# A change to a kernel

A Trainium2 kernel in raw Bass. Each change is traced through the code before it is run; then its result is given, and at the end why.

## The inputs

From the reference program:

~~~python
kernel_name = 'mk_xattn_ffn_d1_seqx_r4_b9a22c'
~~~

The reference program's inputs, by name, type and shape:

~~~text
x: float32 [4, 512, 512]
ctx_1024: float32 [4, 512, 256]
L0_xattn_Wq: float32 [512, 512]
L0_xattn_bq: float32 [512]
L0_xattn_Wk: float32 [256, 512]
L0_xattn_bk: float32 [512]
L0_xattn_Wv: float32 [256, 512]
L0_xattn_bv: float32 [512]
L0_xattn_Wkv_dca: float32 [256, 1024]
L0_xattn_bkv_dca: float32 [1024]
L0_xattn_qn_w: float32 [32]
L0_xattn_qn_b: float32 [32]
L0_xattn_kn_w: float32 [32]
L0_xattn_kn_b: float32 [32]
L0_xattn_kn_dca_w: float32 [32]
L0_xattn_kn_dca_b: float32 [32]
L0_xattn_Wo: float32 [512, 512]
L0_xattn_bo: float32 [512]
L0_ffn_lut: float32 [16]
L0_ffn_gate_idx: int32 [1376, 512]
L0_ffn_up_idx: int32 [1376, 512]
L0_ffn_down_idx: int32 [512, 1376]
~~~

## The kernel

This version passes the check below. Parts that the changes do not touch are left out, as marked.

~~~python
from contextlib import ExitStack
import concourse.bass as bass
from concourse import mybir
# ... lines 4 to 10 stand in the diff
P = 128
B, S, D = 4, 512, 512
KD = 256
H, HD = 16, 32
DCA = 16
INTER = 1376
NLUT = 16
T = S // P
KQ, KC = D // P, KD // P
G = H * HD // P
HG = P // HD
HALF = H // 2
NU = 2 * T
NS = T * H // 2
NR = 2 * G * T
# ... lines 26 to 40 stand in the diff
PRODUCTS = ([("gate_up", i) for i in range(0, 5)] + [("down", 0, 0), ("down", 0, 2)]
            + [("gate_up", i) for i in range(5, 9)] + [("down", 1, 0), ("down", 1, 2)]
            + [("gate_up", i) for i in range(9, IT)] + [("down", 2, 0), ("down", 2, 2)])
FFN_SLOT = dict(zip([1, 3, 5, 7, 9] + [S_ONE + m for m in (2, 5, 8, 11, 14, 17, 20, 22, 25, 27)] + [S_SHIFT, S_SHIFT + 1], PRODUCTS))
# ... lines 45 to 51 stand in the diff
TURN_AT = {4: 0, 5: 1, 10: 2, 11: 3}
def nth(batch, per, k):
    base, ahead = batch
    return base * per + (ahead * per + k)
def xattn_ffn(nc, A, out):
    nc.disable_value_cache = True
    ctx = ExitStack()
    with ctx:
        def sb(name, shape, dt):
            return ctx.enter_context(nc.sbuf_tensor(name, shape, dt))
        wf_hi = sb("wf_hi", [P, WCOLS], F16)
        wf_lo = sb("wf_lo", [P, WCOLS], F16)
        wq = [sb(f"wq{i}", [P, KQ, D], F16) for i in range(2)]
        wk = [sb(f"wk{i}", [P, KC, D], F16) for i in range(2)]
        wv = [sb(f"wv{i}", [P, KC, D], F16) for i in range(2)]
        wd = [sb(f"wd{i}", [P, KC, 2 * D], F16) for i in range(2)]
        wo = [sb(f"wo{i}", [P, G, D], F16) for i in range(2)]
        b16 = {n: sb("b16_" + n, [P, D], F16) for n in ("q", "k", "d", "o")}
# ... lines 70 to 83 stand in the diff
        xvar = sb("xvar", [P, 2, 2], F32)
        xrstd = sb("xrstd", [P, 2, 2], F32)
        hvar = sb("hvar", [P, 2, H], F32)
        hrstd = sb("hrstd", [P, 2, H], F32)
        nmax = sb("nmax", [P, 2, T, H], F32)
# ... lines 89 to 96 stand in the diff
            a = at[0]
            at[0] += n
            assert at[0] <= words, at[0]
            return arena[:, a:a + n]
        def tiles16(n):
            return [cut(n * S // 2).bitcast(F16).rearrange("p (k s) -> p k s", k=n) for _ in range(2)]
        xs = [cut(D) for _ in range(2)]
        blk = [cut(H * 96 // 2).bitcast(F16).rearrange("p (h c) -> p h c", h=H) for _ in range(2)]
# ... lines 105 to 112 left out
        a_end = at[0]
        sd = arena[:, a_p:a_p + T * H * DCA].rearrange("p (r k) -> p r k", k=DCA)
        at[0] = a_p
        cT = tiles16(KC)
        c0 = {n: [cut(KC * P // 2).bitcast(F16).rearrange("p (k s) -> p k s", k=KC) for _ in range(2)] for n in "md"}
        at[0] = a_end - KQ * S
        xT2 = tiles16(KQ)
        assert at[0] == a_end
        kT = cut(H * S // 2).bitcast(F16).rearrange("p (h s) -> p h s", h=H)
        xT = tiles16(KQ)
        a_x = at[0]
        x2 = cut(T * D).rearrange("p (t n) -> p t n", t=T)
        a_h = at[0]
# ... lines 126 to 132 stand in the diff
        st_kv = [cut(KC * D) for _ in range(2)]
        st_o = cut(G * D)
        at[0] = a_stage + 6144
        st_d = cut(KC * 2 * D)
        assert at[0] <= a_end - KQ * S
        pat = [blk[i].rearrange("p h c -> p (h c)")[:, 0:HALF * HD].rearrange("p (h c) -> p h c", h=HALF) for i in range(2)]
# ... lines 139 to 166 stand in the diff
            def row(name, lo, hi):
                return A[name][lo:hi].rearrange("(o n) -> o n", o=1)
            def load_x(batch, t, src):
                sp.dma_start(xs[t % 2], src).then_inc(s[f"x_in{t % 2}"], 16)
            flat = A["x"].rearrange("b s n -> (b s n)")
# ... lines 172 to 189 stand in the diff
                sp.dma_start(lnw[key][DCA:P, :], row(name, 0, HD).to_broadcast([P - DCA, HD])).then_inc(s["small_in"], 16)
            for key, name in (("kw0", "kn_dca_w"), ("kb0", "kn_dca_b")):
                sp.dma_start(lnw[key][0:DCA, :], row(name, 0, HD).to_broadcast([DCA, HD])).then_inc(s["small_in"], 16)
            sp.dma_start(st_d.rearrange("p (k n) -> p k n", k=KC),
# ... lines 194 to 221 stand in the diff
                    sp.wait_ge(s["out_stored"], sp.snap(b * (16 * T)))
                sp.dma_start(x2, A["x"][bass.ds(b, 1)].rearrange("a (t p) n -> p (a t) n", p=P)).then_inc(s["res_in"], 16)
            def store(b, static):
                val = (lambda v: v) if static else sp.snap
                for t in range(T):
                    dst = tile_of(flat_out, val(xaddr(b, 0, t)))
                    sp.wait_ge(s["down_evac"], val(b * (3 * T) + (2 * T + t + 1)))
                    sp.dma_start(dst, x2[:, t, :]).then_inc(s["out_stored"], 16)
            def batch(b, first):
                val = (lambda v: v) if first else sp.snap
                src = [tile_of(flat, val(xaddr(b, 1, t))) for t in range(T)]
                if not first:
                    sp.wait_ge(s["hsum_set"], val(b * NU + NU))
# ... lines 235 to 251 left out
        def _(pool):
# ... lines 253 to 257 left out
            def link(ins):
                n[0] += 1
                ins.then_inc(s["pool_chain"], 1)
                pool.wait_ge(s["pool_chain"], n[0])
            pool.memset(mhalf[:, :], -0.5).then_inc(s["ident_set"], 1)
            link(pool.memset(ident[:, :], 0.0))
            pool.affine_select(out=ident[:, :], in_=ident[:, :], compare_op=ALU.not_equal, fill=1.0, base=0,
                               pattern=[[-1, P]], channel_multiplier=1).then_inc(s["ident_set"], 1)
            link(pool.memset(ident_h[:, :], 0.0))
            pool.affine_select(out=ident_h[:, :], in_=ident_h[:, :], compare_op=ALU.not_equal, fill=1.0, base=0,
                               pattern=[[-1, P]], channel_multiplier=1).then_inc(s["ident_set"], 1)
            pool.memset(ones[:, :], 1.0 / 64)
            link(pool.memset(ones_m[:, :], 1.0 / 64))
            link(pool.memset(ones_d[:, :], 0.0))
            pool.memset(ones_m[:, 0:DCA], 0.0)
            pool.memset(ones_d[:, 0:DCA], 1.0 / 64).then_inc(s["ident_set"], 1)
            link(pool.memset(pat[0], 0.0))
            link(pool.memset(pat[1], 0.0))
            for j in range(HALF):
                for i in range(2):
# ... lines 278 to 299 stand in the diff
                    m = rows(it)
                    pool.wait_ge(s["h_set"], nth(f, IT, it + 1))
                    take_wait()
                    pool.tensor_scalar(hT[0][0:m, it % RING, :], sg[it % 2][0:m, :], 1.0, 0.0, ALU.mult, ALU.add)\
                        .then_inc(s["h_hi"], 1)
            def norm(kind, t, bt):
                i = t % 2
                pool.wait_ge(s[f"var{kind}"], nth(bt, T, t + 1))
                pool.tensor_tensor(xrstd[:, kind - 1, i:i + 1], xvar[:, kind - 1, i:i + 1], mhalf[:, 0:1],
                                   ALU.pow).then_inc(s[f"rstd{kind}"], 1)
            def bias(b_):
                if b_ in "kd":
                    pool.wait_ge(s["b_cent"], "kd".index(b_) + 1)
# ... lines 313 to 316 left out
                pool.tensor_tensor(b16[b_][64:P, :], st_b[b_][64:P, :], b16[b_][64:P, :], ALU.subtract).then_inc(s["bias_set"], 1)
                pool.wait_ge(s["bias_set"], "qkdo".index(b_) + 1)
            def split_context(bt):
                pool.wait_ge(s["cT_lo"], nth(bt, 1, 1))
                take_wait()
                for i in range(2):
                    pool.memset(c0["m"][i], 0.0)
                    last = pool.memset(c0["d"][i], 0.0)
# ... lines 325 to 327 left out
                for i in range(2):
                    pool.tensor_scalar(c0["m"][i][:, :, DCA:P], cT[i][:, :, DCA:P], 1.0, 0.0, ALU.mult, ALU.add)
                    last = pool.tensor_scalar(c0["d"][i][:, :, 0:DCA], cT[i][:, :, 0:DCA], 1.0, 0.0, ALU.mult, ALU.add)
# ... lines 331 to 334 left out
            def core(a, before, between, nxt, prev):
                def rstd(u):
                    pool.wait_ge(s["hvar_set"], nth(a, NU, u + 1))
                    pool.tensor_tensor(hrstd[:, u % 2, :], hvar[:, u % 2, :], mhalf[:, :], ALU.pow).then_inc(s["hrstd_set"], 1)
                def scale(u):
                    w, bb = ((lnw["qw"], lnw["qb"]) if u < T else (lnw["kw0"], lnw["kb0"]) if u == T
                             else (lnw["kw"], lnw["kb"]))
                    v3 = heads(qn[u % 2])
                    pool.wait_ge(s["qc_set"], nth(a, NU, u + 1))
                    pool.tensor_tensor(v3, v3, w[:, :].unsqueeze(1).to_broadcast([P, H, HD]), ALU.mult).then_inc(s["mul_set"], 1)
                    pool.wait_ge(s["mul_set"], nth(a, NU, u + 1))
                    pool.tensor_tensor(v3, v3, bb[:, :].unsqueeze(1).to_broadcast([P, H, HD]), ALU.add).then_inc(s["qn_set"], 1)
                rstd(0)
                if prev is not None:
                    tail(prev)
                else:
                    for b_ in "kdo":
                        bias(b_)
                for u in range(NU + 2):
                    before(u)
                    if u + 1 < NU:
                        rstd(u + 1)
                    if u < NU:
                        scale(u)
                    if u == 0:
                        split_context(a)
                    between(u)
                for slot in range(S_ONE, S_TWO):
                    before(slot)
                    between(slot)
                for n_ in range(G * T):
                    if nxt is not None and n_ in NORM_AT:
# ... lines 367 to 378 stand in the diff
            core((B - 1, 0), nothing, ffn_of((B - 2, 0)), None, (B - 2, 0))
            tail((B - 1, 0))
            for piece in FFN:
# ... lines 382 to 408 stand in the diff
                    m = rows(it)
                    act.wait_ge(s["gate_done"], nth(f, IT, it + 1))
                    if it >= 2:
                        act.wait_ge(s["h_lo"], nth(f, IT, it - 1))
                    act.activation(sg[it % 2][0:m, :], ps[0:m, FB, :], ACT.Tanh, scale=0.5 / WS).then_inc(s["tanh_set"], 1)
            def turn(kind, t, bt):
                act.wait_ge(s[f"ps{kind}"], nth(bt, T, t + 1))
                bank = LB[kind - 1][t]
                act.activation((xT if kind == 1 else xT2)[0][:, :, t * P:(t + 1) * P],
                               ps[:, bank, :].rearrange("p (k s) -> p k s", k=KQ), ACT.Copy).then_inc(s[f"hi{kind}"], 1)
            def context_hi(bt):
                act.wait_ge(s["ctx_in"], nth(bt, 16, 16))
                act.activation(cT[0].rearrange("p k s -> p (k s)"), ctx_raw, ACT.Copy).then_inc(s["cT_hi"], 1)
# ... lines 422 to 429 left out
            def core(a, between, nxt, prev):
# ... lines 431 to 433 left out
                def block_hi(u):
# ... lines 435 to 437 left out
                    src = heads(qn[u % 2])
# ... lines 439 to 442 left out
                def block_out(u):
                    act.wait_ge(s["blk_ps"], nth(a, 2 * NU, 2 * u + 1))
                    dst = qT if u < T else kT
# ... lines 446 to 464 left out
                for m in range(NS):
                    t, p = divmod(m, H // 2)
                    act.wait_ge(s["max_set"], nth(a, NS, m + 1))
                    for j in range(2):
                        h = 2 * p + j
                        sc = ps[:, SC + 2 * (m % 3) + j, DCA:S]
                        last = act.activation(sc, sc, ACT.Exp, bias=nmax[:, 0, t, h:h + 1], accum_out=den[:, 0, t, h:h + 1])
# ... lines 472 to 483 left out
                for half in range(2):
                    last = act.activation(qT[96:P, half * HALF, :], ps16(AB)[96:P, half * S:(half + 1) * S], ACT.Copy)
# ... lines 486 to 510 left out
            act.wait_ge(s["w_cent"], 2)
            act.activation(fl(wk[0]), st_kv[0], ACT.Copy, scale=WS)
            act.activation(fl(wv[0]), st_kv[1], ACT.Copy, scale=WS).then_inc(s["w_hi"], 1)
            square((0, 0), 0)
            square((0, 0), 1)
            act.wait_ge(s["w_cent"], 3)
            act.activation(fl(wd[0]), st_d, ACT.Copy, scale=WS).then_inc(s["w_hi"], 1)
            act.wait_ge(s["wo_in"], 16)
            act.activation(fl(wo[0]), st_o, ACT.Copy, scale=WS).then_inc(s["w_hi"], 1)
            act.wait_ge(s["pat_ps"], 2)
            for t in range(T):
                for half in range(2):
# ... lines 523 to 531 stand in the diff
            core((B - 1, 0), ffn_of((B - 2, 0)), None, (B - 2, 0))
            tail((B - 1, 0))
            for piece in FFN:
                ffn((B - 1, 0), piece)
        @block.vector
        def _(dve):
            n = [0]
            def take_wait():
                dve.memset(idle[:, 0:1], 0.0)
            def link(ins):
                n[0] += 1
                ins.then_inc(s["dve_chain"], 1)
                dve.wait_ge(s["dve_chain"], n[0])
            def centre(v):
                r = v.shape[1]
# ... lines 547 to 583 stand in the diff
                dve.tensor_tensor(hT[1][0:m, it % RING, :], sg[it % 2][0:m, :], hT[0][0:m, it % RING, :], ALU.subtract)\
                   .then_inc(s["h_lo"], 1)
            def ffn(f, piece):
                if piece[0] == "gate_up":
                    it = piece[1]
                    m = rows(it)
                    g = sg[it % 2][0:m, :]
                    dve.wait_ge(s["tanh_set"], nth(f, IT, it + 1))
                    dve.scalar_tensor_tensor(out=g, in0=g, scalar=1.0, in1=ps[0:m, FB, :], op0=ALU.add, op1=ALU.mult)\
                       .then_inc(s["gate_used"], 1)
                    dve.wait_ge(s["gate_used"], nth(f, IT, it + 1))
                    dve.wait_ge(s["up_done"], nth(f, IT, it + 1))
                    dve.scalar_tensor_tensor(out=g, in0=g, scalar=0.5 / (WS * WS), in1=ps[0:m, FB + 1, :], op0=ALU.mult,
                                             op1=ALU.mult).then_inc(s["h_set"], 1)
                elif piece[0] == "low":
                    ffn_low(f, piece[1])
                else:
                    _, grp, t0 = piece
# ... lines 602 to 607 left out
            def norm(kind, t, bt):
                i, kk = t % 2, kind - 1
                src, dst = (xs[i], xs[i]) if kind == 1 else (x2[:, t, :], ln2[t])
                if kind == 1:
                    dve.wait_ge(s[f"x_in{i}"], nth(bt, 8 * T, 16 * (t // 2 + 1)))
                else:
                    dve.wait_ge(s["x2_set"], nth(bt, T, t + 1))
                if t >= 2:
                    dve.wait_ge(s[f"xn{kind}"], nth(bt, T, t - 1))
                dve.bn_stats(stat[:, kk, i, :], src).then_inc(s[f"stat{kind}"], 1)
                dve.wait_ge(s[f"stat{kind}"], nth(bt, T, t + 1))
                take_wait()
                dve.bn_aggr(mv[:, kk, i, :], stat[:, kk, i, :]).then_inc(s[f"mean{kind}"], 1)
                dve.wait_ge(s[f"mean{kind}"], nth(bt, T, t + 1))
                dve.tensor_scalar(xvar[:, kk, i:i + 1], mv[:, kk, i, 1:2], EPS_X, None, ALU.add).then_inc(s[f"var{kind}"], 1)
                dve.wait_ge(s[f"rstd{kind}"], nth(bt, T, t + 1))
                dve.tensor_scalar(dst, src, mv[:, kk, i, 0:1], xrstd[:, kk, i:i + 1], ALU.subtract, ALU.mult)\
                   .then_inc(s[f"xn{kind}"], 1)
            def turn(kind, t, bt):
                dve.wait_ge(s[f"hi{kind}"], nth(bt, T, t + 1))
                cols = slice(t * P, (t + 1) * P)
# ... lines 629 to 663 left out
            def core(a, between, nxt, prev):
                def block_lo(u):
                    dve.wait_ge(s["blk_hi"], nth(a, NU, u + 1))
                    o = blk[u % 2]
                    c_0 = 2 * HD if u < T else HD
                    dve.tensor_tensor(o[:, :, c_0:c_0 + HD], heads(qn[u % 2]), o[:, :, 0:HD], ALU.subtract).then_inc(s["blk_set"], 1)
                def block_out(u):
                    dve.wait_ge(s["blk_ps"], nth(a, 2 * NU, 2 * u + 2))
                    dst = qT if u < T else kT
# ... lines 673 to 712 left out
                for w in range(2):
                    last = dve.tensor_copy(caug[:, :, :, w, 0], shift[:, w, :, :])
                last.then_inc(s["c_hi"], 1)
                dve.wait_ge(s["c_hi"], nth(a, 1, 1))
                for w in range(2):
                    last = dve.tensor_tensor(caug[:, :, :, w, 1], shift[:, w, :, :], caug[:, :, :, w, 0], ALU.subtract)
# ... lines 719 to 727 left out
                for n_ in range(G * T):
# ... lines 729 to 734 left out
                            turn(1, TURN_AT[n_], nxt)
                    between(S_TWO + n_)
                attn_lo(G - 1)
            fl = lambda a: a[:, :, :].rearrange("p k n -> p (k n)")
            def low(dst, src, hi):
                return dve.scalar_tensor_tensor(out=dst, in0=src, scalar=WS, in1=hi, op0=ALU.mult, op1=ALU.subtract)
            def bias(b_):
# ... lines 742 to 747 stand in the diff
            dve.wait_ge(s["wq_in"], 16)
            centre(heads(st_q)).then_inc(s["w_cent"], 1)
            n_small = 4 + 2 + 4 + 2 + 2
            dve.wait_ge(s["small_in"], 16 * n_small)
            dve.wait_ge(s["w_cent"], 1)
            link(centre(heads(st_b["q"])))
            bias("q")
            turn(1, 0, (0, 0))
            turn(1, 1, (0, 0))
            dve.wait_ge(s["w_hi"], 1)
            low(fl(wq[1]), st_q, fl(wq[0])).then_inc(s["w_lo"], 1)
# ... lines 759 to 762 left out
            dve.wait_ge(s["wkv_in"], 32)
            centre(heads(st_kv[0])).then_inc(s["w_cent"], 1)
            dve.wait_ge(s["wd_in"], 16)
            dk = st_d.rearrange("p (k n) -> p k n", k=KC)
            dve.wait_ge(s["w_cent"], 2)
            link(centre(heads(dk[:, 0, 0:D])))
            centre(heads(dk[:, 1, 0:D])).then_inc(s["w_cent"], 1)
            dve.wait_ge(s["w_cent"], 3)
            for b_ in "kd":
                last = centre(heads(st_b[b_]))
                last.then_inc(s["b_cent"], 1)
# ... lines 774 to 784 stand in the diff
            low(fl(wv[1]), st_kv[1], fl(wv[0])).then_inc(s["w_lo"], 1)
            normalise((0, 0), 0)
            dve.wait_ge(s["w_hi"], 3)
            low(fl(wd[1]), st_d, fl(wd[0])).then_inc(s["w_lo"], 1)
# ... lines 789 to 796 stand in the diff
            core((B - 1, 0), ffn_of((B - 2, 0)), None, (B - 2, 0))
            tail((B - 1, 0))
            tail_end((B - 1, 0))
            for piece in FFN:
                ffn((B - 1, 0), piece)
        @block.tensor
        def _(pe):
            pe.wait_ge(s["pat_set"], 1)
            pe.wait_ge(s["ident_set"], 4)
            for i in range(2):
                for j in range(HALF):
                    last = pe.transpose(ps16(TB + i)[96:P, j * P:(j + 1) * P], pat[i][:, j, :], ident_h[:, :])
                last.then_inc(s["pat_ps"], 1)
            def product(dst, terms, wait=None):
# ... lines 811 to 816 left out
                for i, (l, r) in enumerate(todo):
                    last = pe.matmul(dst, l, r, start=(i == 0), stop=(i == len(todo) - 1))
                return last
            both = lambda f: [f(0), f(1)]
            def ffn(f, piece):
                wf = (wf_hi, wf_lo)
                if piece[0] == "gate_up":
                    it = piece[1]
                    m = rows(it)
                    if it == 0:
# ... lines 827 to 837 stand in the diff
                    lo, hi = DOWN[grp]
                    if t0 == 0:
                        pe.wait_ge(s["h_lo"], nth(f, IT, hi))
                        pe.wait_ge(s["h_set"], nth(f, IT, (5, 9, IT)[grp]))
                    for t in (t0, t0 + 1):
                        if t >= 2 and grp < 2:
# ... lines 844 to 851 stand in the diff
                pe.wait_ge(s[f"xn{kind}"], nth(bt, T, t + 1))
                if t >= 2 and kind == 1:
                    pe.wait_ge(s["lo1"], nth(bt, T, t - 1))
                for k in range(KQ):
                    last = pe.transpose(ps[:, bank, k * P:(k + 1) * P], src[:, k * P:(k + 1) * P], ident[:, :])
                last.then_inc(s[f"ps{kind}"], 1)
            def tail(b):
                pe.wait_ge(s["aT_lo"], nth(b, G, G))
# ... lines 860 to 868 left out
            def core(a, between, nxt, prev):
                def project(u):
                    t = u % T
                    cols = slice(t * P, (t + 1) * P)
# ... lines 873 to 898 left out
                def transpose_blocks(u):
                    pe.wait_ge(s["blk_set"], nth(a, NU, u + 1))
                    for half in range(2):
                        if u:
                            pe.wait_ge(s["blk_act" if half == 0 else "blk_dve"], nth(a, NU, u))
                        for j in range(HALF):
                            last = pe.transpose(ps16(TB + half)[0:96, j * P:(j + 1) * P], blk[u % 2][:, half * HALF + j, :], ident_h[:, :])
# ... lines 906 to 921 left out
                for m in range(NS):
# ... lines 923 to 925 left out
                    for j in range(2):
                        h = 2 * p + j
                        last = pe.matmul(ps[:, SC + 2 * (m % 3) + j, :], qT[0:96, h, t * P:(t + 1) * P], kT[0:96, h, :], start=True, stop=True)
# ... lines 929 to 934 left out
                for half in range(2):
                    for t in range(T):
                        last = pe.transpose(ps16(AB)[96:P, half * S + t * P:half * S + (t + 1) * P],
# ... lines 938 to 941 left out
                def scores_t(n_):
# ... lines 943 to 945 left out
                    for p in range(2):
# ... lines 947 to 949 left out
                        for j in range(2):
                            h = g * HG + 2 * p + j
                            last = pe.matmul(ps[:, SC + 2 * (r % 2) + j, :], kT[:, h, kt * P:(kt + 1) * P], qT[:, h, :], start=True, stop=True)
                        last.then_inc(s["ST_done"], 1)
                def weigh_values(n_):
                    g, kt = divmod(n_, T)
                    pe.wait_ge(s["probs_set"], nth(a, NR, 2 * n_ + 2))
                    if kt == 0 and g >= 2:
                        pe.wait_ge(s["aT_lo"], nth(a, G, g - 1))
                    for j in range(HG):
                        h = g * HG + j
                        last = pe.matmul(ps[j * HD:(j + 1) * HD, AB + g % 2, :], v_sb[:, kt, h * HD:(h + 1) * HD], probs[n_ % 2][:, j, :],
                                         start=(kt == 0), stop=(kt == T - 1), tile_position=(0, j * HD))
                    last.then_inc(s["pv_done"], 1)
                for n_ in range(G * T + 1):
                    if n_ < G * T:
                        scores_t(n_)
# ... lines 967 to 981 stand in the diff
            core((B - 1, 0), ffn_of((B - 2, 0)), None, (B - 2, 0))
            tail((B - 1, 0))
            tail_end((B - 1, 0))
            for piece in FFN:
                ffn((B - 1, 0), piece)
def kernel(**inputs):
    import numpy as np
# ... lines 989 to 991 left out
    src = {k.replace("L0_xattn_", "").replace("L0_ffn_", ""): np.asarray(v) for k, v in inputs.items()}
# ... lines 993 to 1002 left out
    bias = np.concatenate([src["bk"], src["bv"]]).reshape(H, 2, HD)
# ... lines 1004 to 1010 left out
    down = np.pad(src["down_idx"].T, ((0, IT * P - INTER), (0, 0))).reshape(IT, P, D).transpose(1, 0, 2).reshape(P, IT * D)
# ... lines 1012 to 1016 left out
~~~

## The check

Each version is built for the chip and then run in the instruction-level simulator with its race detector on. The run must end, and the outputs must be finite and agree with the reference within bounds. A version can fail by a data race, a semaphore race, a deadlock, NaN or inf, wrong values, a read of memory that it has not written, or a refusal by the build. The simulator fills memory that was never written with NaN and refuses most reads of bytes that still belong to an earlier tile. The race detector takes semaphore waits and drains, with what follows from them, as order. Queue order serves between TensorE's matmuls and transposes, except in the row-tile case below; on another engine it does not order a compute instruction's write after an earlier compute instruction's read, whatever the distance. It also counts as data races, when nothing orders them, two engines on one PSUM bank and 32-partition quadrant, reads included; two matmuls from different row tiles of one tiling mode into one bank and quadrant; and two Pool instructions in which different Q7 cores both read or both write the same 16 partitions, the cores being counted from each operand's start partition. A wait on an engine's compute instruction covers its earlier compute instructions. Most reads of SBUF or PSUM bytes last written under another tensor's name are refused, padding included.

## Change 1, to the kernel above

~~~diff
--- before.py
+++ after.py
@@ -4,7 +4,6 @@
 F32 = mybir.dt.float32
 F16 = mybir.dt.float16
 I32 = mybir.dt.int32
-U16 = mybir.dt.uint16
 ALU = mybir.AluOpType
 ACT = mybir.ActivationFunctionType
 AX_X = mybir.AxisListType.X
@@ -26,15 +25,23 @@
 IT = -(-INTER // P)
 LAST = INTER - (IT - 1) * P
 WCOLS = 2 * KQ * INTER + IT * D
-UP0, DN0 = KQ * INTER, 2 * KQ * INTER
-NCH = 40
-CH = WCOLS // NCH
+NCH = 3 * IT
+NJ, NR4 = 4, 4
+STAGES, EARLY = 4, 4
 QK_SCALE = float(HD) ** -0.5
 WS = 256.0
 EPS_X, EPS_H = 1e-5, 1e-6
 RING = 5
 DOWN = ((0, 4), (4, 8), (8, IT))
-assert NCH * CH == WCOLS and T == 4
+assert NJ * NR4 == NLUT and T == 4
+def block_at(it):
+    return WCOLS if it == IT else it * (2 * KQ * P + D)
+def gate_up_at(which, i, it):
+    return block_at(it) + (which * KQ + i) * (P if it < IT - 1 else LAST)
+def down_at(it):
+    return block_at(it + 1) - D
+CHUNKS = [span for it_ in range(IT) for span in (
+    (block_at(it_), gate_up_at(1, 0, it_)), (gate_up_at(1, 0, it_), down_at(it_)), (down_at(it_), block_at(it_ + 1)))]
 S_ONE = NU + 2
 S_SHIFT = S_ONE + NS
 S_TWO = S_SHIFT + 2
@@ -45,7 +52,8 @@
 FFN_SLOT.update({slot + 1: ("low", p[1]) for slot, p in list(FFN_SLOT.items()) if p[0] == "gate_up"})
 FFN = [FFN_SLOT[slot] for slot in sorted(FFN_SLOT)]
 LOOKUP_SLOT = {slot: c for c, slot in enumerate(
-    list(range(S_ONE)) + [S_ONE + i * NS // 20 for i in range(20)] + [S_SHIFT, S_SHIFT + 1] + [S_TWO + 2 * i for i in range(8)])}
+    list(range(S_ONE)) + [S_ONE + 3 * i + 1 for i in range(10)] + [S_SHIFT]
+    + [S_TWO + n_ for n_ in (0, 1, 2, 3, 6, 7, 8, 9, 12, 13, 14, 15)])}
 assert len(FFN) == len(PRODUCTS) + IT and len(LOOKUP_SLOT) == NCH
 AUG = ((0, 1, HG), (0, HG, HALF), (HALF, HALF + 1, H))
 NORM_AT = {2: 0, 3: 1, 8: 2, 9: 3}
@@ -70,14 +78,11 @@
         ones = sb("ones", [P, P], F16)
         ones_m = sb("ones_m", [P, P], F16)
         ones_d = sb("ones_d", [P, P], F16)
-        bvm, bvd, bvs = (sb(n, [P, G], F32) for n in ("bvm", "bvd", "bvs"))
+        bvs = sb("bvs", [P, G], F32)
         lnw = {n: sb("ln_" + n, [P, HD], F32) for n in ("qw", "qb", "kw", "kb", "kw0", "kb0")}
         ident = sb("ident", [P, P], F32)
         ident_h = sb("ident_h", [P, P], F16)
-        lut = sb("lut", [P, NLUT], F32)
-        lut_d = sb("lut_d", [P, NLUT // 2], F32)
         mhalf = sb("mhalf", [P, H], F32)
-        cmean = sb("cmean", [P, 64], F32)
         idle = sb("idle", [P, 5], F32)
         stat = sb("stat", [P, 2, 2, 6], F32)
         mv = sb("mv", [P, 2, 2, 2], F32)
@@ -89,8 +94,7 @@
         den = sb("den", [P, 2, T, H], F32)
         shift = sb("shift", [P, 2, T, H], F32)
         caug = sb("caug", [P, T, H, 2, 2], F16)
-        l_spare = sb("l_spare", [P, CH], F32)
-        words = 50 * 512
+        words = 51 * 512
         arena = sb("arena", [P, words], F32)
         at = [0]
         def cut(n):
@@ -126,7 +130,7 @@
         hT = tiles16(RING)
         ln2 = [arena[:, a_h + i * D:a_h + (i + 1) * D] for i in range(T)]
         sg = [cut(D) for _ in range(2)]
-        assert at[0] == words
+        assert at[0] == words - 512
         aT = [[qT[:, HG * g + i, :] for g in range(G)] for i in range(2)]
         at[0] = a_stage
         st_q = cut(KQ * D)
@@ -139,28 +143,43 @@
         at[0] = a_x
         st_b = {n: cut(D) for n in "qkdo"}
         at[0] = a_x
-        l_leaf = [cut(CH) for _ in range(8)]
-        l_w = [l_leaf[0], cut(CH), l_spare[:, :]]
-        l_idx = [cut(CH).bitcast(I32) for _ in range(2)]
-        l_b0 = [cut(CH // 2).bitcast(U16) for _ in range(2)]
-        l_m = [cut(CH // 2).bitcast(U16) for _ in range(3)]
+        wide = lambda: cut(NR4 * 256).bitcast(F16)
+        oh_late = [wide() for _ in range(2)]
+        l_rep = [wide() for _ in range(2)]
+        l_oh = [wide() for _ in range(2)] + oh_late
+        assert at[0] == words
+        at[0] = a_end - KQ * S
+        cmean = cut(64)
+        bvm, bvd = cut(G), cut(G)
+        STEP = block_at(1)
+        c_at = WCOLS - D
+        i_at = c_at - STAGES * 2 * STEP
+        l_idx = [wf_lo[:, i_at + i * 2 * STEP:i_at + (i + 1) * 2 * STEP].bitcast(I32) for i in range(STAGES)]
+        l_c = [wf_lo[:, c_at + i * P:c_at + (i + 1) * P].rearrange("p (q k) -> p q k", q=NJ) for i in range(2)]
+        l_small = wf_lo[:, c_at + 2 * P:WCOLS].bitcast(F32)
+        eye4, eye4b = l_small[:, 0:32], l_small[:, 32:64]
+        lut_w, lut_l, l_j = (l_small[:, 64 + 4 * i:68 + 4 * i] for i in range(3))
+        lut_h = l_small[:, 76:78].bitcast(F16)
+        assert i_at >= 0
         ps = ctx.enter_context(nc.psum_tensor("ps", [P, 8, 512], F32))
         SC, VB, TB, AB, FB = 0, 0, 2, 4, 6
         LB = ((FB, FB + 1, FB, FB + 1), (TB, TB + 1, FB, FB + 1))
         ps16 = lambda bank: ps[:, bank, :].bitcast(F16)
-        names = """wq_in wkv_in wd_in wo_in small_in lut_in idx_in0 idx_in1
-            ident_set pat_set pat_ps pat_copied pool_chain dve_chain w_hi w_cent b_cent w_lo bias_set lut_ready
-            b0_set mask_set leaf_act leaf_pool pair_a pair_b tree_a tree_b l_selected l_hi l_lo
+        names = """wq_in wkv_in wd_in wo_in small_in lut_in idx_in0 idx_in1 idx_in2 idx_in3
+            idx_16 rep_in0 rep_in1
+            ident_set pat_set pat_ps pat_copied pool_chain dve_chain w_hi w_cent b_cent w_lo bias_set lut_ready j_set
+            oh_set oh_used l_out
             x_in0 x_in1 ctx_in res_in out_stored cT_hi cT_lo c0_zero c0_set
             stat1 mean1 var1 rstd1 xn1 ps1 hi1 lo1 stat2 mean2 var2 rstd2 xn2 ps2 hi2 lo2
             proj_done v_done v_evac sq_set hsum_set hvar_set hrstd_set qc_set mul_set qn_set blk_hi blk_set blk_ps blk_act blk_dve
             S_done max_set S_exp dca_max sd_set ed_set den_set ln_set shift_set c_hi c_set aug_ps aug_act aug_dve
             ST_done probs_set pv_done aT_hi aT_lo wo_done x2_set
-            gate_done up_done tanh_set gate_used h_set h_hi h_lo down_done down_evac""".split()
+            gate_done up_done tanh_set gate_used h_set h_hi h_lo down_done down_evac""".split() + [f"idx_out{it}" for it in range(IT)]
         s = {n: ctx.enter_context(nc.semaphore(n)) for n in names}
         heads = lambda a: a.rearrange("p (h d) -> p h d", d=HD)
         rows = lambda it: P if it < IT - 1 else LAST
         down_bank = lambda grp, t: TB + t % 2 if grp == 2 and t >= 2 else FB + t % 2
+        idx16 = nc.dram_tensor("idx16", (P, WCOLS), F16, kind="Internal").ap()
         block = ctx.enter_context(nc.Block())
         @block.sync
         def _(sp):
@@ -172,18 +191,45 @@
             flat_out = out.rearrange("b s n -> (b s n)")
             tile_of = lambda a, first: a[bass.ds(first, P * D)].rearrange("(p n) -> p n", n=D)
             xaddr = lambda base, ahead, t: base * (S * D) + (ahead * (S * D) + t * (P * D))
+            def load_idx(it):
+                if it >= STAGES:
+                    sp.wait_ge(s["idx_16"], it - STAGES + 1)
+                m = rows(it)
+                gate_up = A["idx"][:, 0:2 * KQ * INTER].rearrange("p (i n) -> p i n", i=2 * KQ)[:, :, it * P:it * P + m]
+                down = A["idx"][:, 2 * KQ * INTER + it * D:2 * KQ * INTER + (it + 1) * D]
+                dst = l_idx[it % STAGES]
+                sp.dma_start(dst[:, 0:2 * KQ * m].rearrange("p (i n) -> p i n", i=2 * KQ), gate_up).then_inc(s[f"idx_in{it % STAGES}"], 16)
+                sp.dma_start(dst[:, 2 * KQ * m:2 * KQ * m + D], down).then_inc(s[f"idx_in{it % STAGES}"], 16)
+            def store_idx(it):
+                cols = slice(block_at(it), block_at(it + 1))
+                sp.wait_ge(s["idx_16"], it + 1)
+                sp.dma_start(idx16[:, cols], wf_hi[:, cols]).then_inc(s[f"idx_out{it}"], 16)
+                if it + STAGES < IT:
+                    load_idx(it + STAGES)
+            def load_rep(c):
+                lo, hi = CHUNKS[c]
+                if c % 3 == 0:
+                    sp.wait_ge(s[f"idx_out{c // 3}"], 16)
+                if c >= 2:
+                    sp.wait_ge(s["oh_set"], NJ * (c - 1))
+                src = idx16[:, lo:hi].rearrange("(g k) n -> k g n", g=NR4)
+                for r in range(NR4):
+                    dst = l_rep[c % 2][r * 32:(r + 1) * 32, 0:NR4 * (hi - lo)].rearrange("p (g n) -> p g n", g=NR4)
+                    sp.dma_start(dst, src).then_inc(s[f"rep_in{c % 2}"], 16)
             for t in range(2):
                 load_x((0, 0), t, tile_of(flat, xaddr(0, 0, t)))
             sp.dma_start(st_q.rearrange("p (k n) -> p k n", k=KQ),
                          A["Wq"].rearrange("(k p) n -> p k n", p=P)).then_inc(s["wq_in"], 16)
+            load_idx(0)
             for i, n in enumerate(("Wk", "Wv")):
                 sp.dma_start(st_kv[i].rearrange("p (k n) -> p k n", k=KC),
                              A[n].rearrange("(k p) n -> p k n", p=P)).then_inc(s["wkv_in"], 16)
-            sp.dma_start(lut[:, :], row("lut", 0, NLUT).to_broadcast([P, NLUT])).then_inc(s["lut_in"], 16)
+            for r in range(NR4):
+                sp.dma_start(lut_w[r * 32:(r + 1) * 32, :], row("lut", r * NJ, (r + 1) * NJ).to_broadcast([32, NJ])).then_inc(s["lut_in"], 16)
             for n, src in (("q", row("bq", 0, D)), ("k", row("bk", 0, D)), ("d", row("bkv_dca", 0, D)), ("o", row("bo", 0, D))):
                 sp.dma_start(st_b[n], src.to_broadcast([P, D])).then_inc(s["small_in"], 16)
-            sp.dma_start(bvm[:, :], A["bv"]).then_inc(s["small_in"], 16)
-            sp.dma_start(bvd[:, :], A["bvd"]).then_inc(s["small_in"], 16)
+            sp.dma_start(bvm, A["bv"]).then_inc(s["small_in"], 16)
+            sp.dma_start(bvd, A["bvd"]).then_inc(s["small_in"], 16)
             for key, name in (("qw", "qn_w"), ("qb", "qn_b"), ("kw", "kn_w"), ("kb", "kn_b")):
                 sp.dma_start(lnw[key][:, :], row(name, 0, HD).to_broadcast([P, HD])).then_inc(s["small_in"], 16)
             for key, name in (("kw0", "kn_w"), ("kb0", "kn_b")):
@@ -194,28 +240,33 @@
                          A["Wkv_dca"].rearrange("(k p) n -> p k n", p=P)).then_inc(s["wd_in"], 16)
             sp.dma_start(st_o.rearrange("p (k n) -> p k n", k=G),
                          A["Wo"].rearrange("(k p) n -> p k n", p=P)).then_inc(s["wo_in"], 16)
-            for c in range(2):
-                sp.dma_start(l_idx[c], A["idx"][:, c * CH:(c + 1) * CH]).then_inc(s[f"idx_in{c}"], 16)
             for t in range(2, T):
                 sp.wait_ge(s["ps1"], t - 1)
                 load_x((0, 0), t, tile_of(flat, xaddr(0, 0, t)))
+            for it in range(1, STAGES):
+                load_idx(it)
+            for it in range(EARLY):
+                store_idx(it)
+            load_rep(0)
+            load_rep(1)
             sp.wait_ge(s["w_lo"], 5)
             sp.dma_start(ctx_raw.rearrange("p (k n) -> p k n", k=KC),
                          A["ctxT"][0].rearrange("(k p) n -> p k n", p=P)).then_inc(s["ctx_in"], 16)
             for c in range(2, NCH):
-                sp.wait_ge(s["mask_set"], c - 1)
-                sp.dma_start(l_idx[c % 2], A["idx"][:, c * CH:(c + 1) * CH]).then_inc(s[f"idx_in{c % 2}"], 16)
-                if c == NCH - 12:
+                if EARLY + c - 2 < IT:
+                    store_idx(EARLY + c - 2)
+                if c == 14:
                     sp.wait_ge(s["hsum_set"], NU)
                     for t in range(2):
                         load_x((0, 1), t, tile_of(flat, xaddr(0, 1, t)))
-                if c == NCH - 3:
+                if c == 26:
                     for t in range(2, T):
                         sp.wait_ge(s["ps1"], T + t - 1)
                         load_x((0, 1), t, tile_of(flat, xaddr(0, 1, t)))
+                load_rep(c)
             def load_residual(b, first, last):
                 if first:
-                    sp.wait_ge(s["l_lo"], NCH)
+                    sp.wait_ge(s["oh_used"], NJ * NCH)
                 elif last:
                     sp.wait_ge(s["out_stored"], 16 * T * (B - 1))
                 else:
@@ -278,22 +329,22 @@
                     link(pool.memset(pat[i][:, j, 4 * j:4 * j + 2], 1.0))
                 link(pool.memset(pat[0][0:DCA, j, 4 * j:4 * j + 2], 0.0))
                 link(pool.memset(pat[0][0:DCA, j, 4 * j + 2:4 * j + 4], 1.0))
-            pool.memset(cmean[:, 0:1], 0.0).then_inc(s["pat_set"], 1)
-            def lookup_leaves(c):
-                pool.wait_ge(s["b0_set"], c + 1)
-                if c:
-                    pool.wait_ge(s["l_selected"], c)
-                else:
-                    pool.wait_ge(s["lut_ready"], 2)
-                    pool.wait_ge(s["bias_set"], 4)
-                for j in range(4, 8):
-                    last = pool.tensor_scalar(l_leaf[j], l_b0[c % 2], lut_d[:, j:j + 1], lut[:, 2 * j:2 * j + 1],
-                                              ALU.mult, ALU.add)
-                last.then_inc(s["leaf_pool"], 1)
-            def lookup_low(c):
-                cols = slice(c * CH, (c + 1) * CH)
-                pool.wait_ge(s["l_hi"], c + 1)
-                pool.tensor_tensor(wf_lo[:, cols], l_w[c % 3], wf_hi[:, cols], ALU.subtract).then_inc(s["l_lo"], 1)
+            pool.memset(idle[:, 0:1], 0.0).then_inc(s["pat_set"], 1)
+            def convert(it):
+                lo, hi = block_at(it), block_at(it + 1)
+                pool.wait_ge(s[f"idx_in{it % STAGES}"], 32 * (it // STAGES + 1))
+                pool.tensor_copy(wf_hi[:, lo:hi], l_idx[it % STAGES][:, 0:hi - lo]).then_inc(s["idx_16"], 1)
+            def lookup_constants():
+                pool.tensor_tensor(eye4, ident[:, 0:32], ident[:, 32:64], ALU.add)
+                link(pool.tensor_tensor(eye4b, ident[:, 64:96], ident[:, 96:128], ALU.add))
+                pool.wait_ge(s["lut_in"], 16 * NR4)
+                pool.tensor_tensor(eye4, eye4, eye4b, ALU.add)
+                link(pool.tensor_scalar(lut_w, lut_w, WS, 0.0, ALU.mult, ALU.add))
+                link(pool.tensor_scalar(lut_h, lut_w, 1.0, 0.0, ALU.mult, ALU.add))
+                link(pool.tensor_tensor(lut_l, lut_w, lut_h, ALU.subtract))
+                eyes = eye4.unsqueeze(1).to_broadcast([P, NJ, 32])
+                pool.tensor_tensor(l_c[0], eyes, lut_h.unsqueeze(2).to_broadcast([P, NJ, 32]), ALU.mult)
+                pool.tensor_tensor(l_c[1], eyes, lut_l.unsqueeze(2).to_broadcast([P, NJ, 32]), ALU.mult).then_inc(s["lut_ready"], 1)
             def ffn(f, piece):
                 if piece[0] == "gate_up":
                     it = piece[1]
@@ -367,12 +418,16 @@
                         norm(1, NORM_AT[n_], nxt)
                     before(S_TWO + n_)
                     between(S_TWO + n_)
-            for t in range(T):
-                norm(1, t, (0, 0))
             nothing = lambda slot: None
-            core((0, 0), lambda slot: lookup_leaves(LOOKUP_SLOT[slot]) if slot in LOOKUP_SLOT else None,
-                 lambda slot: lookup_low(LOOKUP_SLOT[slot] - 1) if LOOKUP_SLOT.get(slot, 0) else None, (0, 1), None)
-            lookup_low(NCH - 1)
+            norm(1, 0, (0, 0))
+            norm(1, 1, (0, 0))
+            lookup_constants()
+            convert(0)
+            norm(1, 2, (0, 0))
+            norm(1, 3, (0, 0))
+            for it in range(1, EARLY):
+                convert(it)
+            core((0, 0), lambda slot: convert(EARLY + slot) if EARLY + slot < IT else None, nothing, (0, 1), None)
             ffn_of = lambda f: lambda slot: ffn(f, FFN_SLOT[slot]) if slot in FFN_SLOT else None
             with pool.Fori(0, B - 2) as b:
                 core((b, 1), nothing, ffn_of((b, 0)), (b, 2), (b, 0))
@@ -382,27 +437,13 @@
                 ffn((B - 1, 0), piece)
         @block.scalar
         def _(act):
-            def lookup_leaves(c):
-                act.wait_ge(s["b0_set"], c + 1)
-                if c == 0:
-                    act.wait_ge(s["lut_ready"], 2)
-                    act.wait_ge(s["bias_set"], 4)
-                if c >= 3:
-                    act.wait_ge(s["l_lo"], c - 2)
-                for j in (0, 1, 3, 2):
-                    if c and j:
-                        act.wait_ge(s["tree_a" if j == 2 else "pair_a"], c)
-                    last = act.activation(l_w[c % 3] if j == 0 else l_leaf[j], l_b0[c % 2], ACT.Identity,
-                                          scale=lut_d[:, j:j + 1], bias=lut[:, 2 * j:2 * j + 1])
-                last.then_inc(s["leaf_act"], 1)
-            def lookup_high(c):
-                act.wait_ge(s["l_selected"], c + 1)
-                act.activation(wf_hi[:, c * CH:(c + 1) * CH], l_w[c % 3], ACT.Copy).then_inc(s["l_hi"], 1)
-            def lookup(c):
-                if c:
-                    lookup_high(c - 1)
-                if c + 1 < NCH:
-                    lookup_leaves(c + 1)
+            def lookup_out(c):
+                lo, hi = CHUNKS[c]
+                act.wait_ge(s["oh_used"], NJ * (c + 1))
+                if lo < i_at <= hi - 1 or (c == 0 and i_at == 0):
+                    act.wait_ge(s["idx_16"], IT)
+                act.activation(wf_hi[:, lo:hi], ps[:, FB, 0:hi - lo], ACT.Copy)
+                act.activation(wf_lo[:, lo:hi], ps[:, FB + 1, 0:hi - lo], ACT.Copy).then_inc(s["l_out"], 1)
             def ffn(f, piece):
                 if piece[0] == "gate_up":
                     it = piece[1]
@@ -523,9 +564,8 @@
                     act.activation(kT[96:P, half * HALF:(half + 1) * HALF, t * P:(t + 1) * P],
                                    ps16(TB + min(t, 1))[96:P, :].rearrange("p (h s) -> p h s", h=HALF), ACT.Copy)\
                        .then_inc(s["pat_copied"], 1)
-            lookup_leaves(0)
-            core((0, 0), lambda slot: lookup(LOOKUP_SLOT[slot]) if slot in LOOKUP_SLOT else None, (0, 1), None)
-            lookup_high(NCH - 1)
+            core((0, 0), lambda slot: lookup_out(LOOKUP_SLOT[slot] - 1) if LOOKUP_SLOT.get(slot, 0) else None, (0, 1), None)
+            lookup_out(NCH - 1)
             ffn_of = lambda f: lambda slot: ffn(f, FFN_SLOT[slot]) if slot in FFN_SLOT else None
             with act.Fori(0, B - 2) as b:
                 core((b, 1), ffn_of((b, 0)), (b, 2), (b, 0))
@@ -547,37 +587,18 @@
                 link(dve.tensor_reduce(cmean[:, 0:r], v, AX_X, ALU.add))
                 link(dve.tensor_scalar(cmean[:, 0:r], cmean[:, 0:r], 1.0 / HD, None, ALU.mult))
                 return dve.tensor_tensor(v, v, cmean[:, 0:r].unsqueeze(2).to_broadcast([P, r, HD]), ALU.subtract)
-            low16 = lambda c: l_idx[c % 2].bitcast(U16).rearrange("p (n e) -> p n e", e=2)[:, :, 0]
-            def lookup_bit0(c):
-                dve.wait_ge(s[f"idx_in{c % 2}"], 16 * (c // 2 + 1))
-                if c >= 2:
-                    dve.wait_ge(s["leaf_act"], c - 1)
-                    dve.wait_ge(s["leaf_pool"], c - 1)
-                dve.tensor_scalar(l_b0[c % 2], low16(c), 1, None, ALU.bitwise_and).then_inc(s["b0_set"], 1)
-            def lookup(c):
-                if c + 1 < NCH:
-                    lookup_bit0(c + 1)
-                if c:
-                    dve.wait_ge(s["l_selected"], c)
-                for i in range(3):
-                    last = dve.tensor_scalar(l_m[i], low16(c), 2 << i, None, ALU.bitwise_and)
-                last.then_inc(s["mask_set"], 1)
-                w = l_w[c % 3]
-                L = l_leaf
-                dve.wait_ge(s["mask_set"], c + 1)
-                dve.wait_ge(s["leaf_act"], c + 1)
-                dve.copy_predicated(w, l_m[0], L[1])
-                dve.copy_predicated(L[2], l_m[0], L[3]).then_inc(s["pair_a"], 1)
-                dve.wait_ge(s["leaf_pool"], c + 1)
-                dve.copy_predicated(L[4], l_m[0], L[5])
-                dve.copy_predicated(L[6], l_m[0], L[7]).then_inc(s["pair_b"], 1)
-                dve.wait_ge(s["pair_a"], c + 1)
-                dve.copy_predicated(w, l_m[1], L[2]).then_inc(s["tree_a"], 1)
-                dve.wait_ge(s["pair_b"], c + 1)
-                dve.copy_predicated(L[4], l_m[1], L[6]).then_inc(s["tree_b"], 1)
-                dve.wait_ge(s["tree_a"], c + 1)
-                dve.wait_ge(s["tree_b"], c + 1)
-                dve.copy_predicated(w, l_m[2], L[4]).then_inc(s["l_selected"], 1)
+            def one_hot(c):
+                lo, hi = CHUNKS[c]
+                n_ = NR4 * (hi - lo)
+                dve.wait_ge(s[f"rep_in{c % 2}"], 16 * NR4 * (c // 2 + 1))
+                if c == 0:
+                    dve.wait_ge(s["j_set"], 1)
+                    dve.wait_ge(s["bias_set"], 4)
+                for q in range(NJ):
+                    if c:
+                        dve.wait_ge(s["oh_used"], NJ * (c - 1) + q + 1)
+                    dve.tensor_scalar(l_oh[q][:, 0:n_], l_rep[c % 2][:, 0:n_], l_j[:, q:q + 1], None, ALU.is_equal)\
+                       .then_inc(s["oh_set"], 1)
             def ffn_low(f, it):
                 m = rows(it)
                 dve.wait_ge(s["h_hi"], nth(f, IT, it + 1))
@@ -742,6 +763,10 @@
                 link(dve.tensor_scalar(st_b[b_], st_b[b_], WS, None, ALU.mult))
                 link(dve.tensor_scalar(b16[b_][:, :], st_b[b_], 1.0, None, ALU.mult))
                 dve.tensor_tensor(b16[b_][64:P, :], st_b[b_][64:P, :], b16[b_][64:P, :], ALU.subtract).then_inc(s["bias_set"], 1)
+            for r in range(NR4):
+                for q in range(NJ):
+                    last = dve.memset(l_j[r * 32:(r + 1) * 32, q:q + 1], float(NJ * r + q))
+            last.then_inc(s["j_set"], 1)
             dve.wait_ge(s["pat_set"], 1)
             norm(1, 0, (0, 0))
             norm(1, 1, (0, 0))
@@ -774,11 +799,7 @@
                 dve.wait_ge(s["b_cent"], "kd".index(b_) + 1)
             dve.tensor_scalar(lnw["qw"][:, :], lnw["qw"][:, :], QK_SCALE, None, ALU.mult)
             dve.tensor_scalar(lnw["qb"][:, :], lnw["qb"][:, :], QK_SCALE, None, ALU.mult)
-            link(dve.tensor_tensor(bvs[:, :], bvm[:, :], bvd[:, :], ALU.add))
-            dve.wait_ge(s["lut_in"], 16)
-            link(dve.tensor_scalar(lut[:, :], lut[:, :], WS, None, ALU.mult))
-            lp = lut[:, :].rearrange("p (j e) -> p j e", e=2)
-            dve.tensor_tensor(lut_d[:, :], lp[:, :, 1], lp[:, :, 0], ALU.subtract).then_inc(s["lut_ready"], 2)
+            link(dve.tensor_tensor(bvs[:, :], bvm, bvd, ALU.add))
             variance((0, 0), 0)
             dve.wait_ge(s["w_hi"], 2)
             low(fl(wk[1]), st_kv[0], fl(wk[0])).then_inc(s["w_lo"], 1)
@@ -789,8 +810,7 @@
             dve.wait_ge(s["w_hi"], 4)
             low(fl(wo[1]), st_o, fl(wo[0])).then_inc(s["w_lo"], 1)
             variance((0, 0), 1)
-            lookup_bit0(0)
-            core((0, 0), lambda slot: lookup(LOOKUP_SLOT[slot]) if slot in LOOKUP_SLOT else None, (0, 1), None)
+            core((0, 0), lambda slot: one_hot(LOOKUP_SLOT[slot]) if slot in LOOKUP_SLOT else None, (0, 1), None)
             ffn_of = lambda f: lambda slot: ffn(f, FFN_SLOT[slot]) if slot in FFN_SLOT else None
             with dve.Fori(0, B - 2) as b:
                 core((b, 1), ffn_of((b, 0)), (b, 2), (b, 0))
@@ -827,11 +847,11 @@
                         pe.wait_ge(s["lo2"], nth(f, T, T))
                     if it in (5, 9):
                         pe.wait_ge(s["down_evac"], nth(f, 3 * T, T * (1 if it == 5 else 2)))
-                    for o, c_0, used, done in ((0, 0, "gate_used", "gate_done"), (1, UP0, "h_set", "up_done")):
+                    for o, used, done in ((0, "gate_used", "gate_done"), (1, "h_set", "up_done")):
                         if it:
                             pe.wait_ge(s[used], nth(f, IT, it))
                         product(ps[0:m, FB + o, :],
-                                [(both(lambda a_: wf[a_][:, c_0 + i * INTER + it * P:c_0 + i * INTER + it * P + m]),
+                                [(both(lambda a_: wf[a_][:, gate_up_at(o, i, it):gate_up_at(o, i, it) + m]),
                                   both(lambda a_: xT2[a_][:, i, :])) for i in range(KQ)]).then_inc(s[done], 1)
                 elif piece[0] == "down":
                     _, grp, t0 = piece
@@ -844,8 +864,19 @@
                             pe.wait_ge(s["down_evac"], nth(f, 3 * T, grp * T + t - 1))
                         product(ps[:, down_bank(grp, t), :],
                                 [(both(lambda a_: hT[a_][0:rows(i), i % RING, t * P:(t + 1) * P]),
-                                  both(lambda a_: wf[a_][0:rows(i), DN0 + i * D:DN0 + (i + 1) * D])) for i in range(lo, hi)])\
+                                  both(lambda a_: wf[a_][0:rows(i), down_at(i):down_at(i) + D])) for i in range(lo, hi)])\
                             .then_inc(s["down_done"], 1)
+            def look_up(c):
+                lo, hi = CHUNKS[c]
+                w = hi - lo
+                pe.wait_ge(*((s["l_out"], c) if c else (s["lut_ready"], 1)))
+                for q in range(NJ):
+                    pe.wait_ge(s["oh_set"], NJ * c + q + 1)
+                    for a_ in range(2):
+                        for g in range(NR4):
+                            last = pe.matmul(ps[g * 32:(g + 1) * 32, FB + a_, 0:w], l_c[a_][:, q, :], l_oh[q][:, g * w:(g + 1) * w],
+                                             start=(q == 0), stop=(q == NJ - 1), tile_position=(0, g * 32))
+                    last.then_inc(s["oh_used"], 1)
             def turn(kind, t, bt):
                 src = xs[t % 2] if kind == 1 else ln2[t]
                 bank = LB[kind - 1][t]
@@ -967,15 +998,20 @@
                     if n_:
                         weigh_values(n_ - 1)
                     if nxt is not None and n_ in TURN_AT:
+                        if prev is None:
+                            pe.wait_ge(s["l_out"], max(c for slot, c in LOOKUP_SLOT.items() if slot < S_TWO + n_))
                         turn(1, TURN_AT[n_], nxt)
+                    if prev is None and n_ - 1 in TURN_AT and n_ not in TURN_AT:
+                        pe.wait_ge(s["lo1"], nth(nxt, T, TURN_AT[n_ - 1] + 1))
                     if n_ < G * T:
                         between(S_TWO + n_)
             for t in range(T):
                 turn(1, t, (0, 0))
             pe.wait_ge(s["w_lo"], 1)
             pe.wait_ge(s["bias_set"], 1)
-            core((0, 0), lambda slot: None, (0, 1), None)
-            pe.wait_ge(s["l_lo"], NCH)
+            core((0, 0), lambda slot: look_up(LOOKUP_SLOT[slot] - 1) if LOOKUP_SLOT.get(slot, 0) else None, (0, 1), None)
+            look_up(NCH - 1)
+            pe.wait_ge(s["l_out"], NCH)
             ffn_of = lambda f: lambda slot: ffn(f, FFN_SLOT[slot]) if slot in FFN_SLOT else None
             with pe.Fori(0, B - 2) as b:
                 core((b, 1), ffn_of((b, 0)), (b, 2), (b, 0))
~~~

### Trace

**Step 1. Hunks in order.**
- U16, CH, UP0 and DN0 go. NCH = 3·IT; NJ, NR4, STAGES, EARLY, `block_at`, `gate_up_at`, `down_at` and CHUNKS arrive.
- LOOKUP_SLOT is rebuilt.
- bvm, bvd, lut, lut_d, cmean and l_spare stop being tensors; the arena grows to 51·512 words.
- `l_rep` and `l_oh` are cut at a_x. cmean, bvm and bvd move to a_end−2048. Index staging, `l_c` and `l_small` move into wf_lo.
- Semaphores change; DRAM `idx16` is added.
- SP: `load_idx`, `store_idx`, `load_rep`, reordered loads, and a residual wait on oh_used.
- Pool: `convert` and `lookup_constants`; the pat_set memset now targets idle.
- ACT: `lookup_out` from banks 6 and 7.
- DVE: `one_hot` and the l_j memsets.
- PE: new weight addresses, `look_up`, and l_out/lo1 waits around `turn`.

**Step 2. Layout numbers.** IT = 11, LAST = 96, WCOLS = 16640. `block_at(10)` = 15360 and the last block is 8·96+512 = 1280, ending at 16640. Chunks are 512 wide except 30 and 31, which are 384. Slots: 10 + 10 (11, 14, …, 38) + 1 (42) + 12 = 33 = NCH, with no duplicates. The A["idx"] view `(i n)` with i=8 puts gate then up, each m wide, then down, which is the order `gate_up_at` and `down_at` read.

**Step 3. Space.** The arena gains 2048 bytes. Removed: l_spare 1664, lut 64, lut_d 32, cmean 256, bvm and bvd 32, together 2048. The total does not grow. From a_x the old cuts take 2048+2560+1024 = 5632, matching `words - 512`; six `wide()` cuts take 6144, matching `words`.

**Step 4. Do the small buffers clash?** c_at = 16128 and i_at = 16128−12288 = 3840. Each l_idx holds 1536 int32. l_c fills 16128–16384, and l_small the last 256 fp16, or 128 words, of which 78 are used. All offsets are 4-byte aligned. cmean, bvm and bvd lie at a_end−2048, above staging by `assert at[0] <= a_end - KQ * S`. What else sits there is in left-out lines. The printed order reads bvm and bvd in DVE setup, before the first core.

**Step 5. Index staging.** `load_idx(4)` reuses stage 0 after idx_16 ≥ 1, which `convert(0)` increments on completing its read. idx_in0 is waited at 32, 64 and 96, always full sums, and the next round is issued only after Pool passed the previous one. `store_idx(it)` waits idx_16 ≥ it+1. `load_rep` waits `idx_out{c//3}` ≥ 16 at c = 0, 3, …, 30, so the DRAM read follows landed data, the ordering the Trainium skill's DMA page requires. Blocks 4..10 are stored at c = 2..8, ahead of c = 12..30.

**Step 6. Overwrites in wf_hi and wf_lo.** Does ACT write wf_hi while the store still reads it? The chain idx_out → rep_in → oh_set → oh_used → `lookup_out` orders it. In wf_lo the first chunk to touch staging is 7 (3584..4096): `lo < i_at <= hi - 1` holds and ACT waits idx_16 ≥ 11. Later chunks queue behind that wait. Chunk 32 overwrites l_c and l_j (16128..16640) only after oh_used ≥ 132, when PE has read l_c and DVE has finished every `one_hot`.

**Step 7. Pool constants.** The link on eye4b covers the first eye4. The link on lut_w covers the second eye4. lut_h and lut_l are linked before use. `lut_in` is waited at 64 for four DMAs. l_c[1] increments lut_ready, and that completion covers l_c[0]. Adding the four 32-column slices of ident puts a one at column p%32. Every operand starts at partition 0 in SBUF, so no Q7 core crosses into another's partitions.

**Step 8. Arithmetic.** l_rep partition 32r+k holds idx[32g+k, n]; l_j there is 4r+q. With `l_c[a_][:, q, :]` as stationary, the sum over q and r gives lut[idx] at output partition 32g+k. One nonzero term exists, so fp16 high and low parts come out exactly. Width 512 fp32 is one bank. start at q = 0 clears only the written quadrant, so the four g groups in one bank do not harm each other, as the Trainium skill's PSUM page states. The tiles differ in column, not row.

**Step 9. Reuse of l_rep and l_oh.** `one_hot(1)` for q = 3 waits oh_used ≥ 4; `load_rep(2)` waits oh_set ≥ 4; `load_rep(32)` waits oh_set ≥ 124. l_oh[2] and l_oh[3] alias st_b, guarded by bias_set ≥ 4. The x2 load over them waits `NJ * NCH` = 132. Later hT and sg writes follow gate_done, behind PE's l_out wait.

**Step 10. Banks 6 and 7.** `look_up(c)` waits l_out ≥ c, and `lookup_out` waits oh_used ≥ 4(c+1), so ACT and PE alternate. The printed score products stay in banks 0–5. At n_ = 4 and 5 PE waits l_out ≥ 24 before `turn`; `lookup_out(23)` at n_ = 3 supplies 24. At n_ = 6 it waits lo1 ≥ 6 before `look_up(24)`. At n_ = 10 the bound is 28, and at 12 it is lo1 ≥ 8. Setup turns 0 and 1 precede `one_hot(0)` in the DVE stream; turns 2 and 3 there are in left-out lines.

**Step 11. Can the waits close a cycle?** In slot c, PE needs DVE and ACT from the previous lookup slot; ACT and DVE need PE of the same slot. That is the direction gate_up already uses. Pool `convert(8)` at slot 4 needs SP at c = 2. `convert(10)` at slot 6 needs SP at c = 4, which needs `one_hot(1)`. SP at c = 14 needs hsum_set 8, finished in the projection slots, while that chunk is used at slot 23. SP at c = 26 needs ps1 ≥ 6 from n_ = 5, and the chunk is used at n_ = 7. x tiles 2 and 3 then arrive before the norm at n_ = 8. No cycle appears.

**Step 12. The pat_set memset.** It now writes idle[:, 0:1], which DVE's `take_wait` also writes. Are the two ordered? DVE waits `pat_set` ≥ 1 before norm(1, 0), its first `take_wait`, and before that issues only the l_j memsets. The order holds.

**Step 13. Forecast.** The riskiest new access is ACT's wf_lo write over live staging, closed by `act.wait_ge(s["idx_16"], IT)` at chunk 7. Second are lookups sharing banks 6 and 7 with turn, closed by the l_out and lo1 waits. What remains open is the left-out arena cuts around a_end−2048 and left-out bank users. The printed lines point to a pass.

Verdict before the run: it passes the check (chance of passing: 82 in 100).

### Result

The version passed the check. It also gave the right result on a Trainium2 chip.

## Why change 1 passed

A near version failed with a data race:

~~~text
PsumBankConflict: PSUM bank conflict (core 0): PE WRITE(ps) and the earlier DVE READ(ps) both use PSUM bank 6, partitions 0-31, and nothing orders them: the earlier instruction is DVE instruction #299 and engine PE is only synchronized with DVE instructions through #295.
Prior Instruction I-3378 : DVE TensorTensor wait:S[hi1]>=5 out=[dt.float16@arena_set+37888:[[52224, 128], [512, 4], [1, 128]]] in=[dt.float32@ps_set+3072:[[4096, 128], [1, 512]], dt.float16@arena_set+35840:[[52224, 128], [512, 4], [1, 128]]] op=AluOpType.subtract  update:S[lo1]++1
[cut]
~~~

From that version to this one:

~~~diff
--- before.py
+++ after.py
@@ -1002,4 +1002,6 @@
                             pe.wait_ge(s["l_out"], max(c for slot, c in LOOKUP_SLOT.items() if slot < S_TWO + n_))
                         turn(1, TURN_AT[n_], nxt)
+                    if prev is None and n_ - 1 in TURN_AT and n_ not in TURN_AT:
+                        pe.wait_ge(s["lo1"], nth(nxt, T, TURN_AT[n_ - 1] + 1))
                     if n_ < G * T:
                         between(S_TWO + n_)
~~~

Banks 6 and 7 now carry both the lookup products and the transposes of `turn` for x tiles of the next batch. `LB[0]` puts tile 0 in bank 6. DVE reads that bank for the low half and increments `lo1`. In the first core, `turn(1, 0, nxt)` comes at n_ = 4, `turn(1, 1, nxt)` at n_ = 5, and `look_up(24)` at n_ = 6 writes banks 6 and 7 again.

The waits inside `look_up(24)` do not cover that read. `l_out` ≥ 24 is ACT's work from n_ = 3, and `oh_set` ≥ 97 to 100 comes from `one_hot(24)`, issued by DVE at n_ = 3, before its turns. The added `pe.wait_ge(s["lo1"], ...)` waits for 4 + 2 = 6 at n_ = 6, and for 8 at n_ = 12.

Without it the message names a DVE subtract with `wait:S[hi1]>=5`, input at `ps_set+3072` = 6·512, update `lo1`: tile 0's low half. PE was synchronized with DVE only through #295, not #299; the PE write is likely `look_up(24)`. The deciding rule, two engines on one bank and quadrant unordered, is in the message and in the Trainium skill's PSUM page, which calls it a hardware error.

The trace in hindsight. The forecast was right, and step 10 decided it: it found `lo1` ≥ 6 before `look_up(24)` and `lo1` ≥ 8 at n_ = 12, and both recount. Step 13 ranked this sharing second, behind the wf_lo write at chunk 7.

Step 4 is false in "What else sits there is in left-out lines": `xT2 = tiles16(KQ)` is printed at the same a_end − 2048, though other cuts may be left out.

Steps 4 and 10 rested on left-out lines: the arena cuts, the remaining bank users, and setup turns 2 and 3. The pass settles those doubts for the checker; the chip run shows a right result, not every ordering.

To carry over. When a change gives a PSUM bank a second use between existing ones, list every other engine that reads or writes the bank and check that the next TensorE write waits on a semaphore incremented by each one's last access, by a later compute instruction of that engine, or behind a wait on either, since one-hot or evacuation waits issued earlier do not cover it.
